# A change to a kernel

A Trainium2 kernel in raw Bass. Each change is traced through the code before it is run; then its result is given, and at the end why.

## The inputs

From the reference program:

~~~python
kernel_name = 'mk_adaln_ffn_d2_seqx_r8_0f529c'
~~~

The reference program's inputs, by name, type and shape:

~~~text
x: float32 [64, 32, 512]
itok_Bx16_0_63: int32 [64, 16]
itok_B_207_1644: int32 [64]
itok_B_0_7: int32 [64]
L0_cond_Wq: float32 [4096, 512]
L0_cond_Wk: float32 [1024, 512]
L0_cond_Wv: float32 [1024, 512]
L0_cond_Wo: float32 [512, 4096]
L0_cond_q_norm_w: float32 [128]
L0_cond_k_norm_w: float32 [128]
L0_cond_k_cache: float32 [64, 32, 8, 128]
L0_cond_v_cache: float32 [64, 32, 8, 128]
L0_ffn_kernel: int8 [32768]
L1_cond_W: float32 [512, 512]
L1_cond_Wr: float32 [8, 512]
L1_cond_A: float32 [8, 16, 512]
L1_cond_B: float32 [8, 512, 16]
L1_ffn_w_gate: float32 [256, 512]
L1_ffn_s_wgate: float32 [256]
L1_ffn_w_up: float32 [256, 512]
L1_ffn_s_wup: float32 [256]
L1_ffn_w_down: float32 [512, 256]
L1_ffn_s_wdown: float32 [512]
L1_ffn_inv_gate: float32 [512]
L1_ffn_inv_up: float32 [512]
L1_ffn_inv_inter: float32 [256]
~~~

## The kernel

This version passes the check below. Parts that the changes do not touch are left out, as marked.

~~~python
from contextlib import ExitStack
import numpy as np
import concourse.bass as bass
from concourse import mybir
F32 = mybir.dt.float32
F32R = mybir.dt.float32r
BF16 = mybir.dt.bfloat16
I32 = mybir.dt.int32
U32 = mybir.dt.uint32
I8 = mybir.dt.int8
ALU = mybir.AluOpType
ACT = mybir.ActivationFunctionType
AX = mybir.AxisListType
P = 128
BATCH, SEQ, HID = 64, 32, 512
D = 128
HQ, HK = 32, 8
REP = HQ // HK
PAGES, PSIZE, NPP = 64, 32, 16
CACHE = NPP * PSIZE
KEYS = CACHE + SEQ
TOKENS = BATCH * SEQ
TILES = TOKENS // P
BPT = P // SEQ
# ... lines 25 to 29 left out
FOLD = 64
# ... lines 31 to 33 left out
INTER = 256
# ... lines 35 to 39 left out
def wait(eng, sem, count):
    if isinstance(count, int) and count <= 0:
        return
    eng.wait_ge(sem, count)
# ... lines 44 to 51 left out
def pipeline(eng, groups, units, stages, peeled=1):
    for tile in range(peeled):
        lagged(tile, units, stages, tile == 0, False)
    with eng.Fori(peeled, groups) as tile:
        lagged(tile, units, stages, False, False)
    lagged(groups, units, stages, False, True)
# ... lines 58 to 60 left out
ROPED = 2 * UNITS_OF
BANKS = 4
# ... lines 63 to 73 left out
def projections_phase(nc, io, keep, dram, raw):
    with ExitStack() as ctx:
        def sb(name, shape, dt=F32):
            return ctx.enter_context(nc.sbuf_tensor(name, shape, dt))
        def ps(name, shape, dt=F32):
            return ctx.enter_context(nc.psum_tensor(name, shape, dt))
        def sem(name):
            return ctx.enter_context(nc.semaphore(name))
        ident, wo_folded = keep["ident"], keep["wo_folded"]
# ... lines 83 to 103 left out
        staged = keep["x_in"]
        seq_b_i = sb("seq_b_i", [BATCH, 1], I32)
        seq_b = sb("seq_b", [BATCH, 1])
        key_i = sb("key_i", [BATCH, KEYS], I32)
        mask = sb("mask_made", [BATCH, KEYS])
        seq_tok_i = sb("seq_tok_i", [P, TILES], I32)
        row_i = sb("row_i", [P, 1], I32)
        seq_tok = sb("seq_tok", [P, TILES])
# ... lines 112 to 118 stand in the diff
        turned = [ps(f"turned{i}", [P, 512]) for i in range(BANKS)]
        small_loaded = sem("p_small_loaded")
        ident_zero = sem("p_ident_zero")
        ident_made = sem("p_ident_made")
# ... lines 123 to 146 left out
        turned_done = sem("p_turned_done")
        turned_kept = sem("p_turned_kept")
        wo_loaded = [sem(f"p_wo_loaded{i}") for i in range(2)]
        wo_summed = sem("p_wo_summed")
# ... lines 151 to 160 stand in the diff
        RAW_FROM = 6 * UNITS_OF + 10
        def stores_before(u):
            turn = u // BANKS
            values = min(turn, ROPED // BANKS)
            return 16 * (values * BPT + (turn - values))
# ... lines 166 to 177 left out
        def _(sp):
            regs = [sp.alloc_register(f"p_page{i}") for i in range(NPP)]
            def load_chunk(chunk):
                wait(sp, w_lo_made, chunk + 1 - KT)
                sp.dma_start(w_raw[:, chunk % KT, :], io["w_turned"][chunk // KT][:, chunk % KT, :]).then_inc(w_loaded[chunk % KT], 16)
            def load_x(u):
# ... lines 184 to 186 left out
                sp.dma_start(x_raw[:, u % BANKS], io["x_turned"][u].rearrange("p (k t) -> p k t", k=KT)).then_inc(x_loaded[u % BANKS], 16)
# ... lines 188 to 190 left out
            def load_weights(u):
# ... lines 192 to 194 left out
            def load_wo(u):
# ... lines 196 to 199 left out
                sp.dma_start(wo_rows[:, h // 2 % 2, :, :], io["wo_turned"][:, h:h + 2, :]).then_inc(wo_loaded[h // 2 % 2], 16)
# ... lines 201 to 205 left out
            def store(u):
# ... lines 207 to 214 left out
                dst, at = (dram["k"][t], p - 2) if p < 4 else (dram["q"][t], p - 4)
# ... lines 216 to 241 left out
            def load_raw(u):
                i, at = divmod(u - RAW_FROM, 8)
                if at or not 0 <= i < RAW_LOADS:
                    return
                dst, name = ((raw["wide"], "wide_t"), (raw["gate_up"][:, 0], "gate_t"), (raw["gate_up"][:, 1], "up_t"), (raw["down"], "down_t"))[i]
# ... lines 247 to 249 left out
            sp.wait_ge(first_loaded, (2 * NPP + 4) * 16)
        @block.tensor
        def _(pe):
            def project(u):
# ... lines 254 to 265 left out
                for i, k in order:
                    if u == 0 and i == 0:
                        pe.wait_ge(w_lo_made, k + 1)
                    ins = nc.tensor.matmul(proj[u % BANKS][:, :], three[i][0][:, t, k, :], three[i][1][:, k, :],
                                           start=((i, k) == order[0]), stop=((i, k) == order[-1]))
                ins.then_inc(proj_done, 1)
            def turn_out(u):
# ... lines 273 to 279 left out
                for h in range(REP):
                    ins = nc.tensor.transpose(turned[u % BANKS][:, h * P:(h + 1) * P], roped[:, u % BANKS, h * P:(h + 1) * P], ident[:, :])
                ins.then_inc(turned_done, 1)
            in_steps([(project, 0), (turn_out, 3)])
        @block.scalar
        def _(act):
            act.dma_start(seq_tok_i[:, :], io["seqlens_by_row"]).then_inc(small_loaded, 16)
# ... lines 287 to 292 stand in the diff
                act.dma_start(keep["ffn_words"][a * FOLD:(a + 1) * FOLD, :], io["ffn"].rearrange("(p f) -> p f", p=FOLD)).then_inc(small_loaded, 16)
            act.wait_ge(zero_made, 1)
            nc.scalar.activation(eps[:, :], zero[:, :], ACT.Copy, bias=EPS).then_inc(eps_made, 1)
            def high_chunk(chunk):
# ... lines 297 to 303 left out
            def high_x(u):
                if u >= TILES:
# ... lines 306 to 339 left out
            def scale(u):
# ... lines 341 to 345 left out
                for h in range(REP):
                    part = roped[:, s, h * P:(h + 1) * P]
                    ins = nc.scalar.activation(part, part, ACT.Copy, scale=rstd[:, s, h:h + 1])
# ... lines 349 to 359 left out
        def _(dve):
# ... lines 361 to 380 left out
            def whole_turns():
                dve.wait_ge(angle_step, 4)
                nc.vector.tensor_scalar(turns, ang, float(1 / two_pi), ROUND_MAGIC, ALU.mult, ALU.add).then_inc(angle_step, 1)
            def unround():
                dve.wait_ge(angle_step, 5)
                nc.vector.tensor_scalar(turns, turns, -ROUND_MAGIC, None, ALU.add).then_inc(angle_step, 1)
            def reduce_first():
                dve.wait_ge(angle_step, 6)
                nc.vector.scalar_tensor_tensor(red, turns, -c1, ang, ALU.mult, ALU.add).then_inc(angle_step, 1)
            def reduce_second():
                dve.wait_ge(angle_step, 7)
                nc.vector.scalar_tensor_tensor(red, turns, -c2, red, ALU.mult, ALU.add).then_inc(angle_step, 1)
            def reduce_third():
                dve.wait_ge(angle_step, 8)
                nc.vector.scalar_tensor_tensor(red, turns, -c3, red, ALU.mult, ALU.add).then_inc(angle_step, 1)
            def find_wrap():
                dve.wait_ge(angle_step, 9)
                nc.vector.tensor_scalar(wrap, red, float(np.pi / 2), None, ALU.is_gt).then_inc(angle_step, 1)
            def wrap_back():
                dve.wait_ge(angle_step, 10)
                nc.vector.scalar_tensor_tensor(wrap, wrap, -two_pi, red, ALU.mult, ALU.add).then_inc(angle_step, 1)
            def wrap_shift():
                dve.wait_ge(angle_step, 11)
                nc.vector.tensor_scalar(wrap, wrap, float(np.pi / 2), pi, ALU.add, ALU.min).then_inc(angle_step, 1)
            def bound_sine():
                nc.vector.tensor_scalar(red, red, -pi, pi, ALU.max, ALU.min).then_inc(angle_step, 1)
            def bound_cosine():
                dve.wait_ge(angle_step, 12)
                nc.vector.tensor_scalar(wrap, wrap, -pi, None, ALU.max).then_inc(angle_step, 1)
            def swap_norms():
                for name in ("q", "k"):
                    nc.vector.tensor_scalar(swap[name][:, 0:half], norm[name][:, half:D], -1.0, None, ALU.mult)
                    ins = nc.vector.tensor_copy(swap[name][:, half:D], norm[name][:, 0:half])
                ins.then_inc(norms_swapped, 1)
            def mask_inputs():
                dve.wait_ge(keys_counted, 1)
                nc.vector.tensor_copy(seq_b[:, :], seq_b_i[:, :]).then_inc(mask_step, 1)
                nc.vector.tensor_copy(mask[:, :], key_i[:, :]).then_inc(mask_step, 1)
            def make_mask():
                dve.wait_ge(mask_step, 2)
# ... lines 421 to 428 stand in the diff
                    for one in once[at:at + 2]:
                        one()
            def low_chunk(chunk):
# ... lines 432 to 439 left out
            def low_x(u):
                if u >= TILES:
# ... lines 442 to 447 left out
            def rotate(u):
# ... lines 449 to 458 left out
                nc.vector.tensor_tensor(out, src, tab[:, slot, 0, :].unsqueeze(1).broadcast_to([P, REP, D]), ALU.mult).then_inc(straight_made, 1)
                for a in range(2):
# ... lines 461 to 463 left out
                    ins = nc.vector.tensor_tensor(o, i, t, ALU.mult)
                ins.then_inc(crossed_made, 1)
                nc.vector.tensor_reduce(sumsq[:, g, :], squares[:, slot, :].rearrange("p (h c) -> p h c", h=REP), AX.X, ALU.add).then_inc(summed, 1)
# ... lines 467 to 472 left out
            def sum_wo(u):
# ... lines 474 to 478 left out
                nc.vector.tensor_reduce(wo_folded[:, h, :], wo_rows[:, h // 2 % 2, h % 2, :].rearrange("p (a c) -> p c a", c=FOLD), AX.X, ALU.add)\
# ... lines 480 to 482 left out
        def _(pool):
            pool.memset(ident[:, :], 0.0).then_inc(ident_zero, 1)
            pool.iota(key_i[:, :], [[1, KEYS]], base=0, channel_multiplier=0).then_inc(keys_counted, 1)
# ... lines 486 to 491 stand in the diff
            pool.wait_ge(sines, 2)
            pool.wait_ge(norms_swapped, 1)
            def tables(u):
# ... lines 495 to 499 left out
                for i, (angle, weight) in enumerate(((cos, norm[which]), (sin, swap[which]))):
                    nc.gpsimd.tensor_tensor(tab[:, u % 2, i, :].rearrange("p (a c) -> p a c", a=2),
                                            angle[:, u % UNITS_OF, :].unsqueeze(1).broadcast_to([P, 2, D // 2]),
                                            weight[:, :].rearrange("p (a c) -> p a c", a=2), ALU.mult).then_inc(tables_made, 1)
            def add_parts(u):
# ... lines 505 to 510 left out
                nc.gpsimd.tensor_tensor(roped[:, u % BANKS, :], straight[:, slot, :], crossed[:, slot, :], ALU.add).then_inc(rotated, 1)
            in_steps([(tables, 0), (add_parts, 1)])
WIDE = HID + EXPERTS * RANK + EXPERTS
HALF_WIDE = WIDE // 2
LOW = 512 - HALF_WIDE
NARROW = LOW + HID
ROWS_AHEAD = 4
def layer_two_weights(nc, ctx, keep):
    def sb(name, shape, dt=F32):
        return ctx.enter_context(nc.sbuf_tensor(name, shape, dt))
    IT = INTER // P
    return {
        "wide_hi": sb("wide_hi", [P, KT, WIDE], F32R), "wide_lo": sb("wide_lo", [P, KT, WIDE], F32R),
# ... lines 524 to 530 stand in the diff
        "magic": sb("magic", [P, 1]), "minus_magic": sb("minus_magic", [P, 1]),
    }
def attention_phase(nc, io, keep, dram, w, raw):
    with ExitStack() as ctx:
        def sb(name, shape, dt=F32):
            return ctx.enter_context(nc.sbuf_tensor(name, shape, dt))
        def ps(name, shape, dt=F32):
            return ctx.enter_context(nc.psum_tensor(name, shape, dt))
        def sem(name):
            return ctx.enter_context(nc.semaphore(name))
        UNITS = BPT * HK
        CH = CACHE // P
        OG = 4
        LEFT = 9 * PSIZE
        FIRST = 512 - LEFT
        LAST = FIRST + KEYS
        SLOTS = 4
        SPLITS, KEYS_AHEAD, QUERIES_AHEAD = 2, 3, 4
# ... lines 549 to 551 left out
        ident = keep["ident"]
# ... lines 553 to 555 left out
        v_seq = keep["v_seq"] + [sb("v_seq1", [P, CH, HK * D])]
        mask = keep["mask_rows"] + [sb("mask_rows1", [P, KEYS])]
        v_new = keep["v_new"] + [sb(f"v_new{i}", [P, HK // OG * D]) for i in range(1, BPT)]
# ... lines 559 to 565 left out
        new_probs = sb("new_probs", [P, 2, OG, SEQ])
        tick = sb("tick", [P, 1])
        total = sb("total", [P, SLOTS])
        inverse = sb("inverse", [P, SLOTS])
# ... lines 570 to 575 stand in the diff
        new_t = ps("new_t", [P, QUADS, P])
        rows_set = sem("a_rows_set")
        k_loaded = [sem(f"a_k_loaded{i}") for i in range(2)]
        v_loaded = [sem(f"a_v_loaded{i}") for i in range(2)]
        v_new_loaded = [sem(f"a_v_new_loaded{i}") for i in range(BPT)]
# ... lines 581 to 594 left out
        pv_done = sem("a_pv_done")
# ... lines 596 to 625 left out
        def unit_count(tile, unit):
            return tile * UNITS + unit
        def loads_into(tile, unit):
            return tile * 2 + unit // HK // 2 + unit // HK % 2
        def first_sequence(tile, unit):
            return isinstance(tile, int) and tile * UNITS + unit == 0
# ... lines 632 to 638 left out
        def splits_ago(unit, k):
            at = split_count(0, unit) - k
# ... lines 641 to 646 left out
        def seq_of(tile, unit):
            return tile * BPT + unit // HK
        def last_visit(tile, unit):
            return isinstance(tile, int) and tile == TILES and unit == -1
        def heads_of(bank, b, half):
            dst = heads[:, :, :, b * SEQ:(b + 1) * SEQ].rearrange("p (n i) j t -> p n i j t", i=OG)[:, :, bank]
# ... lines 653 to 656 left out
        def _(sp):
            regs = [sp.alloc_register(f"sp_page{i}") for i in range(NPP)]
            def load_keys(tile, unit):
                if unit % HK or first_sequence(tile, unit):
                    return
                par = unit // HK % 2
                b = seq_of(tile, unit)
                wait(sp, masked, unit_count(tile, unit) - HK)
                if isinstance(tile, int) and (tile, unit) == (0, HK):
                    for g in range(BANKS):
                        sp.wait_ge(keep["stored"][g], 16 * (ROPED // BANKS * BPT + (STEPS - ROPED) // BANKS))
                b_at = bass.ds(b, 1)
                sp.dma_start(q_seq[par].rearrange("p h f -> p (h f)"),
                             dram["q"].rearrange("n b p f -> p (n b) f")[:, b_at, :].rearrange("p n f -> p (n f)")).then_inc(q_loaded[par], 16)
                sp.dma_start(k_seq[par][:, NPP].rearrange("p h t -> p (h t)"),
                             dram["k"].rearrange("n b p f -> p (n b) f")[:, b_at, :].rearrange("p n f -> p (n f)")).then_inc(k_loaded[par], 16)
                sp.dma_start(mask[par][:, :], dram["mask"][b_at, :].broadcast_to([P, KEYS])).then_inc(k_loaded[par], 16)
                sp.reg_load(regs, keep["pages"][0:1, bass.ds(b * NPP, NPP)])
                for j in range(NPP):
# ... lines 676 to 692 stand in the diff
                at = unit // HK % BPT
                b_at = bass.ds(seq_of(tile, unit), 1)
                wait(sp, pv_done, unit_count(tile, unit) - PAIR)
                sp.dma_start(v_new[at][:, :],
                             dram["v"].rearrange("b i t n d -> (i t) b (n d)")[:, b_at, :].rearrange("p b f -> p (b f)")).then_inc(v_new_loaded[at], 16)
            rows = [(w["s_down"][:, :], "s_wdown", scales_loaded), (w["s_gate_up"][:, 0, :], "s_wgate", scales_loaded),
                    (w["s_gate_up"][:, 1, :], "s_wup", scales_loaded), (w["lora_b"][:, :], "lora_t", lora_loaded),
                    (w["inv_gu"][:, 0, :], "inv_gate", rows_loaded), (w["inv_gu"][:, 1, :], "inv_up", rows_loaded),
                    (w["inv_inter"][:, :], "inv_inter", rows_loaded)]
# ... lines 702 to 708 stand in the diff
            def load_x(tile, unit):
# ... lines 710 to 722 stand in the diff
                par, h, slot = unit // HK % 2, unit % HK, unit // OG % 2
                first, last = group_heads(unit)
# ... lines 725 to 731 stand in the diff
        def _(dve):
            def make_constants(tile, unit):
                if not isinstance(tile, int) or tile:
                    return
                shape = [P, TILES, EXPERTS]
                if unit == UNITS - 3:
# ... lines 738 to 743 left out
                if unit == UNITS - 2:
# ... lines 745 to 750 left out
            def await_scores(tile, unit):
                par, n = unit // HK % 2, unit_count(tile, unit)
                if unit % HK == 0:
                    wait(dve, k_loaded[par], loads_into(tile, unit) * 16 * K_LOADS)
                dve.wait_ge(scores_done, n + 1)
                nc.vector.memset(tick[:, :], 0.0)
            def mask_and_max(tile, unit):
                par, s = unit // HK % 2, unit % SLOTS
                nc.vector.tensor_tensor_reduce(scored[:, unit % 2, :], scores[:, FIRST:LAST], mask[par][:, :],
                                               -SCALE, 3.0e38, ALU.add, ALU.min, top[:, s:s + 1]).then_inc(masked, 1)
# ... lines 761 to 764 left out
            def normalise(tile, unit):
# ... lines 766 to 768 left out
                nc.vector.tensor_scalar(probs[:, s, 0:CACHE], probs[:, s, 0:CACHE], inverse[:, s:s + 1], None, ALU.mult).then_inc(normed, 1)
            def low_keys(tile, unit):
                if not is_split(unit):
                    return
                par, h, slot = unit // HK % 2, unit % HK, split_slot(unit)
# ... lines 774 to 808 left out
        def _(act):
# ... lines 810 to 852 left out
            def keep_outs(bank):
                def keep(tile, unit):
# ... lines 855 to 863 left out
                    for half in range(2):
                        dst, src = heads_of(bank, unit // HK % BPT - 1 + half, half)
                        ins = nc.scalar.activation(dst, src, ACT.Copy)
# ... lines 867 to 871 left out
            def keep_folded(tile, unit):
# ... lines 873 to 877 left out
                nc.scalar.activation(keep["folded"][:, bass.ds(t, 1), :], new_t[:, 0:1, :], ACT.Copy).then_inc(folded_kept, 1)
# ... lines 879 to 881 left out
        def _(pe):
            def score(tile, unit):
                par, h, n = unit // HK % 2, unit % HK, unit_count(tile, unit)
                if h == 0:
                    wait(pe, k_loaded[par], loads_into(tile, unit) * 16 * K_LOADS)
                    wait(pe, q_loaded[par], loads_into(tile, unit) * 16)
                wait(pe, masked, n)
                if is_split(unit):
# ... lines 890 to 893 left out
                    for low, high in ((FIRST, 512), (512, LAST)):
                        for i, (a, ks) in enumerate(((0, k_lo), (1, k_hi), (0, k_hi))):
                            ins = nc.tensor.matmul(scores[:, low:high], queries[a], ks[:, slot, low - FIRST:high - FIRST], start=(i == 0), stop=(i == 2))
                    ins.then_inc(scores_done, 1)
                    return
                for low, high, first, last in ((FIRST, 512, 0, LEFT // PSIZE), (512, LAST, LEFT // PSIZE, NPP + 1)):
                    ins = nc.tensor.matmul(scores[:, low:high].rearrange("p (j t) -> p j t", t=PSIZE), q_seq[par][:, h, :],
                                           k_seq[par][:, first:last, h, :], start=True, stop=True)
                ins.then_inc(scores_done, 1)
            def turn_probs(tile, unit):
                n, s = unit_count(tile, unit), unit % SLOTS
                pe.wait_ge(normed, n + 1)
                wait(pe, cached_kept, n)
                for c in range(CH):
                    ins = nc.tensor.transpose(cached_t[:, c, :], probs[:, s, c * P:(c + 1) * P], ident[:, :])
                ins.then_inc(cached_turned, 1)
                if unit % OG == OG - 1:
                    wait(pe, new_kept, group_count(tile, unit))
                    if unit % UNITS == 2 * OG - 1:
                        wait(pe, folded_kept, tile + unit // UNITS)
                    nc.tensor.transpose(new_t[:, unit // OG % QUADS, :], new_probs[:, unit // OG % 2].rearrange("p u t -> p (u t)"), ident[:, :])\
                        .then_inc(new_turned, 1)
            def weigh_values(tile, unit):
# ... lines 917 to 923 stand in the diff
                for c in range(CH):
                    ins = nc.tensor.matmul(outs[:, i, quad * P:(quad + 1) * P], v_seq[par][:, c, h * D:(h + 1) * D], probs_t[:, unit % 2, c, :],
                                           start=(c == 0 and quad == 0), stop=False)
                if unit % PAIR == PAIR - 1:
                    last = unit // HK % BPT
                    for at in (last - 1, last):
                        wait(pe, v_new_loaded[at], (tile + unit // UNITS + (1 if at else 0)) * 16)
                    pe.wait_ge(new_kept, group_count(tile, unit) + 1)
                    for quad in range(QUADS):
                        at, pair = last - 1 + quad // 2, quad % 2
                        for i in range(OG):
                            rows = slice(i * SEQ, (i + 1) * SEQ)
                            ins = nc.tensor.matmul(outs[:, i, quad * P:(quad + 1) * P], v_new[at][rows, pair * D:(pair + 1) * D],
                                                   new_probs_t[rows, quad, :], start=False, stop=(quad == QUADS - 1))
                ins.then_inc(pv_done, 1)
            def project(tile, unit):
# ... lines 940 to 942 left out
                pe.wait_ge(outs_kept, (t + 1) * (UNITS // PAIR) * OG)
                wait(pe, new_kept, new_turned_by(t))
                for h in range(HQ):
                    low = h % 2 * FOLD
                    ins = nc.tensor.matmul(new_t[low:low + FOLD, 0, :], wo_folded[:, h, :], heads[:, h // REP, h % REP, :],
                                           start=(h < 2), stop=(h >= HQ - 2))
                ins.then_inc(folded_done, 1)
            def new_turned_by(t):
                quads = (t + 1) * (UNITS // OG)
                return TILES * (UNITS // OG) if isinstance(t, int) and t == TILES - 1 else quads + 1
            pipeline(pe, TILES, UNITS, [(score, HK), (project, HK + 8), (turn_probs, HK + 3), (weigh_values, HK + 4)])
def layer_two_buffers(nc, ctx):
    def sb(name, shape, dt=F32):
        return ctx.enter_context(nc.sbuf_tensor(name, shape, dt))
    ER = EXPERTS * RANK
    IT = INTER // P
    UNROLL = ROWS_AHEAD
    return {
        "x1": sb("x1", [P, 2 * UNROLL, HID]),
        "x_hi": sb("x1_hi", [P, 2, KT, P], F32R),
        "x_lo": sb("x1_lo", [P, 2, KT, P], F32R),
        "logits": sb("logits", [P, 2, EXPERTS]),
        "best": sb("best", [P, 2, 8]),
        "best_at": sb("best_at", [P, 2, 8], U32),
        "best_f": sb("best_f", [P, 2, 2]),
# ... lines 968 to 972 left out
        "x2": sb("x2", [P, 2, HID], BF16),
        "smooth": sb("smooth", [P, 2, 2, HID]),
        "peak": sb("peak", [P, UNROLL, 2]),
        "x_scale": sb("x_scale", [P, UNROLL, 2]),
        "x_rate": sb("x_rate", [P, UNROLL, 2]),
# ... lines 978 to 985 left out
        "i_scale": sb("i_scale", [P, UNROLL, 1]),
# ... lines 987 to 990 left out
def layer_two_phase(nc, io, keep, w, work):
    with ExitStack() as ctx:
        def sb(name, shape, dt=F32):
            return ctx.enter_context(nc.sbuf_tensor(name, shape, dt))
        def ps(name, shape, dt=F32):
            return ctx.enter_context(nc.psum_tensor(name, shape, dt))
        def sem(name):
            return ctx.enter_context(nc.semaphore(name))
        ER = EXPERTS * RANK
        IT = INTER // P
        UNROLL = ROWS_AHEAD
        ident = keep["ident"]
        wide_hi, wide_lo, gate_up_hi, gate_up_lo, down_hi, down_lo = (w[name] for name in
                                                                      ("wide_hi", "wide_lo", "gate_up_hi", "gate_up_lo", "down_hi", "down_lo"))
        lora_b, ffn, inv_gu, inv_inter = (w[name] for name in ("lora_b", "ffn", "inv_gu", "inv_inter"))
        bias, expert, magic, minus_magic = (w[name] for name in ("bias", "expert", "magic", "minus_magic"))
        x_in = keep["x_in"]
# ... lines 1008 to 1015 left out
        result = sb("result", [P, 2, HID])
        wide = ps("wide", [P, 2 * 512])
        outer = ps("outer", [P, 512])
        x_turned = ps("x_turned2", [P, 512])
# ... lines 1020 to 1022 left out
        down_out = ps("down_out", [P, 512])
# ... lines 1024 to 1028 left out
        x1_made = sem("l_x1_made")
# ... lines 1030 to 1077 left out
        def _(sp):
            x_dram = io["x"].rearrange("(n p) d -> p n d", p=P)
            out_dram = io["out"].rearrange("(n p) d -> p n d", p=P)
            def load(n):
# ... lines 1082 to 1084 left out
                sp.wait_ge(x1_made, n + 1 - UNROLL)
                sp.dma_start(x_in[:, u, :], x_dram[:, bass.ds(n, 1), :].rearrange("p n d -> p (n d)")).then_inc(x_loaded[u], 16)
            def store(n):
                b = n % 2
                sp.wait_ge(result_made, n + 1)
                sp.dma_start(out_dram[:, bass.ds(n, 1), :].rearrange("p n d -> p (n d)"), result[:, b, :]).then_inc(stored[b], 16)
            in_order([(load, 0), (store, 4)])
            for b in range(2):
                sp.wait_ge(stored[b], TILES // 2 * 16)
        @block.tensor
        def _(pe):
            def add_ffn(n):
                b = n % 2
                wait(pe, x1_made, n)
                wait(pe, f_lo_made, n - 1)
                nc.tensor.matmul(outer[:, :], keep["folded_lo"][:, b, :], ffn[:, :], start=True, stop=False)
                nc.tensor.matmul(outer[:, :], keep["folded_hi"][:, b, :], ffn[:, :], start=False, stop=True).then_inc(ffn_done, 1)
            def turn_x(n):
                u = n % UNROLL
                pe.wait_ge(x1_made, n + 1)
                wait(pe, x_lo_made, n)
                for k in range(KT):
                    ins = nc.tensor.transpose(x_turned[:, k * P:(k + 1) * P], x1[:, n % (2 * UNROLL), k * P:(k + 1) * P], ident[:, :])
                ins.then_inc(x1_turned, 1)
            def three_passes(out, b, low):
                passes = [(x_hi, wide_lo), (x_lo, wide_hi), (x_hi, wide_hi)]
                for i, (xs, ws) in enumerate(passes):
                    for k in range(KT):
                        ins = nc.tensor.matmul(out, xs[:, b, k, :], ws[:, k, low:low + HALF_WIDE],
                                               start=(i == 0 and k == 0), stop=(i == 2 and k == KT - 1))
                return ins
# ... lines 1116 to 1122 left out
            def turn_hidden(n):
# ... lines 1124 to 1126 left out
                nc.tensor.transpose(gate_turned_in[:, 0:P], hidden[:, b, :], ident[:, :]).then_inc(hidden_turned, 1)
# ... lines 1128 to 1133 left out
            def turn_quant(which):
                bank, done = ((gate_turned_in, gate_turned), (up_turned_in, up_turned))[which]
                def turn_one(n):
# ... lines 1137 to 1142 left out
                    for k in range(KT):
                        ins = nc.tensor.transpose(bank[:, k * P:(k + 1) * P], quant[:, b, which, k * P:(k + 1) * P], ident[:, :])
                    ins.then_inc(done, 1)
                return turn_one
            def gate_or_up(which):
                def product(n):
# ... lines 1149 to 1151 left out
                    for i, part in enumerate((gate_up_lo, gate_up_hi)):
                        for k in range(KT):
                            ins = nc.tensor.matmul(gate_up[:, which * INTER:(which + 1) * INTER], quant_t[:, b, which, k, :],
# ... lines 1155 to 1157 left out
            def turn_inter(n):
# ... lines 1159 to 1166 left out
                for k in range(IT):
                    ins = nc.tensor.transpose(gate_turned_in[:, k * P:(k + 1) * P], i_quant[:, b, k * P:(k + 1) * P], ident[:, :])
# ... lines 1169 to 1181 left out
        def _(act):
# ... lines 1183 to 1224 left out
            def gate_sigmoid(n):
# ... lines 1226 to 1228 left out
                nc.scalar.activation(sigmoid[:, b, :], gate_up[:, 0:INTER], ACT.Sigmoid, scale=x_scale[:, u, 0:1]).then_inc(sigmoid_made, 1)
            def keep_inter(n):
# ... lines 1231 to 1233 left out
                nc.scalar.activation(i_quant_t[:, b, :, :], gate_turned_in[:, 0:INTER].rearrange("p (k c) -> p k c", k=IT), ACT.Identity,
                                     bias=minus_magic[:, 0:1]).then_inc(i_kept, 1)
            in_order([(high_folded, 0), (keep_inter, 4), (round_x(0), 2), (weigh_best, 1), (round_x(1), 2), (keep_quant(0), 2), (keep_hidden, 1), (split_x, 0),
                      (keep_quant(1), 2), (to_bf16, 1), (gate_sigmoid, 2)])
        @block.vector
        def _(dve):
            def make_x1(n):
                u = n % UNROLL
                wait(dve, x_loaded[u], n // UNROLL * 16)
                dve.wait_ge(ffn_done, n + 1)
                nc.vector.tensor_tensor(x1[:, n % (2 * UNROLL), :], outer[:, :], x_in[:, u, :], ALU.add).then_inc(x1_made, 1)
            def split_x(n):
                b = n % 2
                dve.wait_ge(x_hi_made, n + 1)
                nc.vector.tensor_tensor(x_lo[:, b, :, :], x_turned[:, :].rearrange("p (k c) -> p k c", k=KT),
                                        x_hi[:, b, :, :].bitcast(F32), ALU.subtract).then_inc(x_lo_made, 1)
            def bias_logits(n):
                b = n % 2
                dve.wait_ge(narrow_done, n + 1)
                nc.vector.tensor_tensor(logits[:, b, :].unsqueeze(1), wide[:, NARROW + ER:NARROW + ER + EXPERTS].unsqueeze(1),
                                        bias[:, bass.ds(n, 1), :], ALU.add).then_inc(logits_made, 1)
# ... lines 1255 to 1269 left out
            def pick(n):
# ... lines 1271 to 1273 left out
                for i in range(2):
                    ins = nc.vector.tensor_scalar(picks[:, b, i, :], expert[:, :], best_f[:, b, i:i + 1], weight[:, b, i:i + 1], ALU.is_equal, ALU.mult)
                ins.then_inc(picked, 1)
            def add_picks(n):
                b = n % 2
                dve.wait_ge(picked, n + 1)
                nc.vector.tensor_tensor(gates[:, b, :], picks[:, b, 0, :], picks[:, b, 1, :], ALU.add).then_inc(gates_made, 1)
# ... lines 1281 to 1336 left out
            def smooth_inter(n):
                b = n % 2
                dve.wait_ge(inter_clipped, n + 1)
                nc.vector.tensor_tensor(i_smooth[:, b, :], inter_b[:, b, :], inv_inter[:, :], ALU.mult).then_inc(inter_smoothed, 1)
# ... lines 1341 to 1344 left out
            def step_inter(n):
                u = n % UNROLL
                dve.wait_ge(inter_peaked, n + 1)
                nc.vector.tensor_scalar(i_scale[:, u, :], i_peak[:, u, :], 1.0 / QMAX, 1e-8, ALU.mult, ALU.max).then_inc(inter_scaled, 1)
            def rate_inter(n):
                u = n % UNROLL
                dve.wait_ge(inter_scaled, n + 1)
                nc.vector.reciprocal(i_rate[:, u, :], i_scale[:, u, :]).then_inc(inter_rated, 1)
            def round_inter(n):
                u, b = n % UNROLL, n % 2
                dve.wait_ge(inter_rated, n + 1)
                nc.vector.tensor_scalar(i_smooth[:, b, :], i_smooth[:, b, :], i_rate[:, u, 0:1], QMAX, ALU.mult, ALU.min).then_inc(inter_rounded, 1)
            def quantise_inter(n):
                b = n % 2
                dve.wait_ge(inter_rounded, n + 1)
                wait(dve, i_turned, n - 1)
                nc.vector.tensor_scalar(i_quant[:, b, :], i_smooth[:, b, :], -QMAX, ROUND_MAGIC, ALU.max, ALU.add).then_inc(i_quant_made, 1)
            def add_down(n):
                u, b = n % UNROLL, n % 2
                dve.wait_ge(down_done, n + 1)
                wait(dve, stored[b], n // 2 * 16)
                nc.vector.scalar_tensor_tensor(result[:, b, :], down_out[:, :], i_scale[:, u, 0:1], x1[:, n % (2 * UNROLL), :], ALU.mult, ALU.add)\
                    .then_inc(result_made, 1)
            in_order([
                (smooth_for_gate, 2), (smooth_for_up, 2), (peak_x(0), 2), (make_silu, 3), (scale_x(0), 2), (peak_x(1), 2), (rate_x(0), 2), (times_up, 3),
                (bias_logits, 1), (await_logits, 1), (scale_x(1), 2), (take_best, 1), (make_x1, 0), (await_best, 1), (rate_x(1), 2), (find_best, 1),
                (clip_quant(0), 2), (cast_best, 1), (clip_inter, 3), (pick, 1), (clip_quant(1), 2), (add_picks, 1), (smooth_inter, 3), (gate_hidden, 1),
                (peak_inter, 3), (add_down, 4), (step_inter, 3), (rate_inter, 3), (round_inter, 3), (split_x, 0), (quantise_inter, 3)])
        @block.gpsimd
# ... lines 1374 to 1381 left out
def build_program(nc, io):
    dram = {
        "mask": nc.dram_tensor("mask_rows_kept", (BATCH, KEYS), F32).ap(),
        "q": nc.dram_tensor("q_kept", (TILES, BPT, P, HK * P), F32).ap(),
        "k": nc.dram_tensor("k_kept", (TILES, BPT, P, HK * SEQ), F32).ap(),
        "v": nc.dram_tensor("v_kept", (BATCH, HPH, SEQ, HALVES, D), F32).ap(),
    }
    with ExitStack() as ctx:
        def sb(on, name, shape, dt=F32):
            return on.enter_context(nc.sbuf_tensor(name, shape, dt))
        keep = {
            "ident": sb(ctx, "ident", [P, P]),
            "folded": sb(ctx, "folded_out", [P, TILES, P]),
            "x_in": sb(ctx, "x_in", [P, ROWS_AHEAD, HID]),
            "ffn_words": sb(ctx, "ffn_words", [2 * FOLD, HID // 4], I32),
            "folded_hi": sb(ctx, "folded_hi", [P, 2, P], F32R),
            "folded_lo": sb(ctx, "folded_lo", [P, 2, P], F32R),
        }
        with ExitStack() as later:
            work = layer_two_buffers(nc, later)
        with nc.sbuf_tensor("w_early", [P, 2, KT, 512], F32R) as w_early:
# ... lines 1403 to 1409 stand in the diff
            "v_seq": [sb(ctx, "v_seq0", [P, CACHE // P, HK * D])],
# ... lines 1411 to 1418 stand in the diff
        attention_phase(nc, io, keep, dram, w, raw)
        layer_two_phase(nc, io, keep, w, work)
INPUTS = {
    "table": "itok_Bx16_0_63", "seqlens": "itok_B_207_1644",
    "q_norm": "L0_cond_q_norm_w", "k_norm": "L0_cond_k_norm_w", "v_cache": "L0_cond_v_cache",
    "ffn": "L0_ffn_kernel", "s_wgate": "L1_ffn_s_wgate", "s_wup": "L1_ffn_s_wup", "s_wdown": "L1_ffn_s_wdown",
    "inv_gate": "L1_ffn_inv_gate", "inv_up": "L1_ffn_inv_up", "inv_inter": "L1_ffn_inv_inter",
}
def kernel(**inputs):
    import numpy as _np
# ... lines 1429 to 1431 left out
    def by_row(per_sequence):
        return _np.repeat(per_sequence.reshape(TILES, BPT).T, SEQ, axis=0)
    data = {name: _np.asarray(inputs[source]) for name, source in INPUTS.items()}
    data["x"] = _np.asarray(inputs["x"]).reshape(TOKENS, HID)
    data["seqlens_by_row"] = by_row(data["seqlens"])
    data["languages_by_row"] = by_row(_np.asarray(inputs["itok_B_0_7"]))
    data["x_turned"] = data["x"].reshape(TILES, P, KT, P).transpose(0, 3, 2, 1).reshape(TILES, P, HID)
    w_all = _np.concatenate([_np.asarray(inputs[f"L0_cond_W{name}"]) for name in "vkq"], axis=0)
# ... lines 1440 to 1445 stand in the diff
                                      _np.asarray(inputs["L1_cond_Wr"]).T], axis=1)
    data["lora_t"] = _np.asarray(inputs["L1_cond_B"]).transpose(0, 2, 1).reshape(EXPERTS * RANK, HID)
    data["gate_t"] = _np.asarray(inputs["L1_ffn_w_gate"]).T
    data["up_t"] = _np.asarray(inputs["L1_ffn_w_up"]).T
    data["down_t"] = _np.asarray(inputs["L1_ffn_w_down"]).T
    nc = _bacc.Bacc("TRN2", target_bir_lowering=False, num_devices=1, dynamic_dma_scratch_size=4096)
    arrays, io = {}, {}
    for name, array in data.items():
        arrays[f"in_{name}"] = _np.ascontiguousarray(array)
        io[name] = nc.dram_tensor(f"in_{name}", array.shape, _mybir.dt.from_np(array.dtype), kind="ExternalInput").ap()
    io["out"] = nc.dram_tensor("out", (TOKENS, HID), _mybir.dt.float32, kind="ExternalOutput").ap()
    build_program(nc, io)
    r = _run(nc, [arrays], core_ids=[0])
    return r.results[0]["out"].reshape(BATCH, SEQ, HID)
~~~

## The check

Each version is built for the chip and then run in the instruction-level simulator with its race detector on. The run must end, and the outputs must be finite and agree with the reference within bounds. A version can fail by a data race, a semaphore race, a deadlock, NaN or inf, wrong values, a read of memory that it has not written, or a refusal by the build. The simulator fills memory that was never written with NaN and refuses most reads of bytes that still belong to an earlier tile.

## Change 1, to the kernel above

~~~diff
--- before.py
+++ after.py
@@ -112,7 +112,12 @@
         row_f = sb("row_f", [P, 1])
         pos = sb("pos", [P, TILES])
         inv = sb("inv", [P, D // 2])
+        page_i = sb("page_i", [P, BATCH * (CACHE // P)], I32)
+        page_f = sb("page_f", [P, BATCH * (CACHE // P)])
+        slot_i = sb("slot_i", [P, 1], I32)
+        slot_f = sb("slot_f", [P, 1])
         zero = sb("zero", [P, 1])
+        value_rows = keep["value_rows"]
         table = lambda buffer: buffer[:, 0:2, :].rearrange("p a (b c) -> p (a b) c", c=D // 2)
         ang, turns, red, wrap = table(straight), table(squares), table(crossed), table(roped)
         proj = [ps(f"proj{i}", [P, 512]) for i in range(BANKS)]
@@ -151,10 +156,12 @@
         stored = keep["stored"]
         zero_made = sem("p_zero_made")
         eps_made = sem("p_eps_made")
+        slots_counted = sem("p_slots_counted")
+        rows_step = sem("p_rows_step")
         raw_loaded = sem("p_raw_loaded")
         first_loaded = sem("p_first_loaded")
         block = ctx.enter_context(nc.Block())
-        SMALL_LOADS = 8
+        SMALL_LOADS = 9
         RAW_LOADS = 4
         ANGLE_STEPS = 14
         LAST = (BLOCKS - 1) * UNITS_OF
@@ -287,6 +294,7 @@
             act.dma_start(inv[:, :], io["inv_freq"].partition_broadcast(P)).then_inc(small_loaded, 16)
             act.dma_start(norm["q"][:, :], io["q_norm"].partition_broadcast(P)).then_inc(small_loaded, 16)
             act.dma_start(norm["k"][:, :], io["k_norm"].partition_broadcast(P)).then_inc(small_loaded, 16)
+            act.dma_start(page_i[:, :], io["pages_by_row"]).then_inc(small_loaded, 16)
             act.dma_start(seq_b_i[:, :], io["seqlens"].rearrange("(b one) -> b one", one=1)).then_inc(small_loaded, 16)
             act.dma_start(keep["pages"][:, :], io["table"].rearrange("(one b) n -> one (b n)", one=1)).then_inc(small_loaded, 16)
             for a in range(2):
@@ -421,8 +429,20 @@
                 nc.vector.tensor_scalar(mask[:, 0:CACHE], mask[:, 0:CACHE], seq_b[:, 0:1], MASKED, ALU.is_ge, ALU.mult).then_inc(mask_step, 1)
                 nc.vector.memset(mask[:, CACHE:KEYS], 0.0).then_inc(mask_step, 1)
             nc.vector.memset(zero[:, :], 0.0).then_inc(zero_made, 1)
+            def turn_pages():
+                nc.vector.tensor_copy(page_f[:, :], page_i[:, :]).then_inc(rows_step, 1)
+            def count_slots():
+                dve.wait_ge(slots_counted, BPT)
+                nc.vector.tensor_copy(slot_f[:, :], slot_i[:, :]).then_inc(rows_step, 1)
+            def row_numbers():
+                dve.wait_ge(rows_step, 2)
+                nc.vector.tensor_scalar(page_f[:, :], page_f[:, :], float(PSIZE), slot_f[:, 0:1], ALU.mult, ALU.add).then_inc(rows_step, 1)
+            def keep_rows():
+                dve.wait_ge(rows_step, 3)
+                nc.vector.memset(value_rows[:, BATCH * (CACHE // P):], 0)
+                nc.vector.tensor_copy(value_rows[:, 0:BATCH * (CACHE // P)], page_f[:, :])
             once = [count_seq, count_rows, place, angles, whole_turns, unround, reduce_first, reduce_second, reduce_third,
-                    find_wrap, wrap_back, wrap_shift, bound_sine, bound_cosine, swap_norms, mask_inputs, make_mask]
+                    find_wrap, wrap_back, wrap_shift, bound_sine, bound_cosine, swap_norms, mask_inputs, make_mask, turn_pages, count_slots, row_numbers, keep_rows]
             def prepare(u):
                 at = 2 * (u - UNITS_OF)
                 if at >= 0:
@@ -486,6 +506,9 @@
             for b in range(BPT):
                 pool.iota(row_i[b * SEQ:(b + 1) * SEQ, :], [[0, 1]], base=0, channel_multiplier=1).then_inc(rows_counted, 1)
                 pool.wait_ge(rows_counted, b + 1)
+            for g in range(BPT):
+                pool.iota(slot_i[g * PSIZE:(g + 1) * PSIZE, :], [[0, 1]], base=0, channel_multiplier=1).then_inc(slots_counted, 1)
+                pool.wait_ge(slots_counted, g + 1)
             pool.wait_ge(ident_zero, 1)
             pool.affine_select(out=ident[:, :], in_=ident[:, :], compare_op=ALU.not_equal, fill=1.0,
                                base=0, pattern=[[-1, P]], channel_multiplier=1).then_inc(ident_made, 1)
@@ -524,7 +547,7 @@
         "gate_up_hi": sb("gate_up_hi", [P, 2, KT, INTER], F32R), "gate_up_lo": sb("gate_up_lo", [P, 2, KT, INTER], F32R),
         "down_hi": sb("down_hi", [P, IT, HID], F32R), "down_lo": sb("down_lo", [P, IT, HID], F32R),
         "lora_b": sb("lora_b", [EXPERTS * RANK, HID]), "ffn": sb("ffn", [2 * FOLD, HID], F32R),
-        "inv_gu": sb("inv_gu", [P, 2, HID]), "inv_inter": sb("inv_inter_row", [P, INTER]),
+        "inv_gu": keep["inv_gu"], "inv_inter": sb("inv_inter_row", [P, INTER]),
         "s_gate_up": keep["x_in"][:, 1, :].rearrange("p (w c) -> p w c", w=2), "s_down": keep["x_in"][:, 0, :],
         "lang_i": sb("lang_i", [P, TILES], I32), "lang": sb("lang", [P, TILES]), "bias": sb("lang_bias", [P, TILES, EXPERTS]),
         "expert_i": sb("expert_i", [P, EXPERTS], I32), "expert": sb("expert_index", [P, EXPERTS]),
@@ -570,6 +593,8 @@
         probs_t = sb("probs_t", [P, 2, CH, P])
         new_probs_t = sb("new_probs_t", [P, QUADS, P])
         heads = keep["heads"]
+        value_rows = keep["value_rows"]
+        rows_now = sb("rows_now", [P, BPT, CH], U32)
         scores = ps("scores", [P, 2 * 512])
         cached_t = ps("cached_t", [P, CH, P])
         outs = ps("outs", [P, OG, 512])
@@ -676,17 +701,6 @@
                     page = sp.snap(regs[j], min_val=0, max_val=PAGES - 1)
                     sp.dma_start(k_seq[par][:, j].rearrange("p h t -> p (h t)"),
                                  io["k_turned"][bass.ds(page, 1), :, :].rearrange("a p f -> (a p) f")).then_inc(k_loaded[par], 16)
-            def load_values(tile, unit):
-                if unit % HK or first_sequence(tile, unit):
-                    return
-                par = unit // HK % 2
-                b = seq_of(tile, unit)
-                sp.reg_load(regs, keep["pages"][0:1, bass.ds(b * NPP, NPP)])
-                wait(sp, pv_done, unit_count(tile, unit) - HK)
-                for j in range(NPP):
-                    page = sp.snap(regs[j], min_val=0, max_val=PAGES - 1)
-                    sp.dma_start(v_seq[par][j % 4 * PSIZE:(j % 4 + 1) * PSIZE, j // 4, :],
-                                 io["v_cache"][bass.ds(page, 1), :, :, :].rearrange("a t h d -> (a t) (h d)")).then_inc(v_loaded[par], 16)
             def load_new_values(tile, unit):
                 if unit % HK or first_sequence(tile, unit):
                     return
@@ -702,7 +716,7 @@
             def load_weights(tile, unit):
                 if not isinstance(tile, int) or tile:
                     return
-                at = {HK + 1: 0, HK + 2: 1, HK + 3: 2, 2 * HK + 1: 3, 2 * HK + 2: 4, 3 * HK + 1: 5, 3 * HK + 2: 6}.get(unit)
+                at = {HK + 1: 0, HK + 2: 1, HK + 3: 2, 2 * HK + 1: 3, 2 * HK + 2: 6}.get(unit)
                 if at is not None:
                     dst, name, loaded = rows[at]
                     sp.dma_start(dst, io[name] if name == "lora_t" else io[name].partition_broadcast(P)).then_inc(loaded, 16)
@@ -710,13 +724,32 @@
                 if isinstance(tile, int) and tile == TILES and 0 <= unit + HK < ROWS_AHEAD:
                     n = unit + HK
                     sp.wait_ge(w_scaled, len(parts) - KT)
+                    if n < 2:
+                        dst, name, loaded = rows[4 + n]
+                        sp.dma_start(dst, io[name].partition_broadcast(P)).then_inc(loaded, 16)
                     sp.dma_start(keep["x_in"][:, n, :], io["x"][n * P:(n + 1) * P, :]).then_inc(x_loaded, 16)
-            pipeline(sp, TILES, UNITS, [(load_keys, 0), (load_new_values, 0), (load_weights, 0), (load_values, HK // 2), (load_x, HK)])
+            pipeline(sp, TILES, UNITS, [(load_keys, 0), (load_new_values, 0), (load_weights, 0), (load_x, HK)])
             sp.wait_ge(rows_loaded, 16 * 3)
             sp.wait_ge(x_loaded, 16 * ROWS_AHEAD)
         @block.gpsimd
         def _(pool):
             pool.iota(w["expert_i"][:, :], [[1, EXPERTS]], base=0, channel_multiplier=0).then_inc(experts_counted, 1)
+            nc.gpsimd.tensor_copy(rows_now[:, 1, :], value_rows[:, CH:2 * CH]).then_inc(rows_set, 1)
+            values = io["v_cache"].rearrange("a t h d -> (a t) (h d)")
+            def load_values(tile, unit):
+                if unit % HK:
+                    return
+                par = unit // HK % 2
+                b = seq_of(tile, unit)
+                at = unit // HK % BPT
+                if first_sequence(tile, unit):
+                    return
+                wait(pool, pv_done, unit_count(tile, unit) - HK)
+                pool.wait_ge(rows_set, b)
+                nc.gpsimd.tensor_copy(rows_now[:, (at + 1) % BPT, :], value_rows[:, bass.ds((b + 1) * CH, CH)]).then_inc(rows_set, 1)
+                for c in range(CH):
+                    nc.gpsimd.indirect_dma_start(v_seq[par][:, c, :], None, values,
+                                                 bass.IndirectOffsetOnAxis(rows_now[:, at, c:c + 1], 0)).then_inc(v_loaded[par], 16)
             def low_queries(tile, unit):
                 if unit % OG:
                     return
@@ -725,7 +758,7 @@
                 pool.wait_ge(q_hi_made, group_count(tile, unit) + 1)
                 nc.gpsimd.tensor_tensor(q_lo[:, slot, first:last, :], q_seq[par][:, h + first:h + last, :],
                                         q_hi[:, slot, first:last, :].bitcast(F32), ALU.subtract).then_inc(q_lo_made, 1)
-            pipeline(pool, TILES, UNITS, [(low_queries, HK - QUERIES_AHEAD)])
+            pipeline(pool, TILES, UNITS, [(low_queries, HK - QUERIES_AHEAD), (load_values, HK // 2)])
             pool.wait_ge(f_hi_made, 1)
             nc.gpsimd.tensor_tensor(keep["folded_lo"][:, :, :], keep["folded"][:, 0:2, :], keep["folded_hi"][:, :, :].bitcast(F32), ALU.subtract)
         @block.vector
@@ -917,7 +950,7 @@
                 par, h, n = unit // HK % 2, unit % HK, unit_count(tile, unit)
                 quad, i = unit // OG % QUADS, unit % OG
                 if h == 0:
-                    wait(pe, v_loaded[par], loads_into(tile, unit) * 16 * NPP)
+                    wait(pe, v_loaded[par], loads_into(tile, unit) * 16 * CH)
                 if quad == 0:
                     wait(pe, outs_kept, (pair_count(tile, unit) - 1) * OG + i + 1)
                 pe.wait_ge(cached_kept, n + 1)
@@ -1403,7 +1436,7 @@
             pass
         keep.update({
             "k_seq": [sb(ctx, "k_seq0", [P, NPP + 1, HK, PSIZE])],
-            "pages": sb(ctx, "pages", [1, BATCH * NPP], I32),
+            "inv_gu": sb(ctx, "inv_gu", [P, 2, HID]),
             "wo_folded": sb(ctx, "wo_folded", [P, HQ, FOLD]),
             "w_early": w_early,
             "q_seq": [sb(ctx, "q_seq0", [P, HK, P])],
@@ -1411,8 +1444,10 @@
             "mask_rows": [sb(ctx, "mask_rows0", [P, KEYS])],
             "v_new": [sb(ctx, "v_new0", [P, HALVES * D])],
             "heads": sb(ctx, "heads", [P, HK, REP, P]),
+            "value_rows": sb(ctx, "value_rows", [P, (BATCH + 1) * (CACHE // P)], U32),
             "stored": [ctx.enter_context(nc.semaphore(f"p_stored{i}")) for i in range(BANKS)],
         })
+        keep["pages"] = keep["inv_gu"][0:1, :, :].rearrange("p a c -> p (a c)").bitcast(I32)
         raw = raw_weights(keep)
         projections_phase(nc, io, keep, dram, raw)
         w = layer_two_weights(nc, ctx, keep)
@@ -1440,6 +1475,7 @@
     data["w_turned"] = w_all.reshape(BLOCKS, 512, KT, P).transpose(0, 3, 2, 1)
     data["wo_turned"] = _np.asarray(inputs["L0_cond_Wo"]).reshape(HID // FOLD, FOLD, HQ, D).transpose(3, 2, 0, 1).reshape(D, HQ, HID)
     data["k_turned"] = _np.asarray(inputs["L0_cond_k_cache"]).transpose(0, 3, 2, 1).reshape(PAGES, D, HK * PSIZE)
+    data["pages_by_row"] = _np.repeat(data["table"].reshape(BATCH, NPP // BPT, BPT).transpose(2, 0, 1).reshape(BPT, -1), PSIZE, axis=0)
     data["ffn"] = _np.ascontiguousarray(data["ffn"]).view(_np.int32)
     data["inv_freq"] = (_np.float32(1.0) / _np.float32(THETA) ** (_np.arange(0, D, 2, dtype=_np.float32) / _np.float32(D))).astype(_np.float32)
     data["wide_t"] = _np.concatenate([_np.asarray(inputs["L1_cond_W"]).T, _np.asarray(inputs["L1_cond_A"]).reshape(EXPERTS * RANK, HID).T,
~~~

### Trace

1. Hunks in order.
   - Projections: adds `page_i`, `page_f` (1024 B each), `slot_i`, `slot_f`, semaphores `p_slots_counted` and `p_rows_step`; `SMALL_LOADS` goes 8 to 9.
   - Scalar queue: one more load, `page_i`. Vector: `turn_pages`, `count_slots`, `row_numbers`, `keep_rows`. Pool: four iotas into `slot_i`.
   - `layer_two_weights`: `inv_gu` becomes `keep["inv_gu"]`.
   - Attention: adds `rows_now` [P,4,4] U32. SP's `load_values` is removed, with its pv_done wait. `load_weights` drops rows 4 and 5, and `load_x` issues them in the epilogue. Pool gets an indirect `load_values`. PE's v_loaded multiplier goes NPP to CH.
   - `build_program`: `pages` allocation becomes `inv_gu` [P,2,HID]; `value_rows` [P,260] U32 is added; `keep["pages"]` becomes a view of partition 0 of `inv_gu`.
   - Host: `pages_by_row`.

2. Are the row numbers the same as before? The old load put page j on partitions j%4*32 onward, chunk j//4. The host array gives row p, column b*4+c = table[b, 4c + p//32], shape 128 x 256. `row_numbers` makes page*32 + p%32, at most 2047, exact in fp32. `value_rows` column b*4+c is then a row of `(a t) (h d)`, and the destination row has HK*D = 1024 elements. The mapping agrees.

3. Is the preparation ordered? `count_slots` waits `slots_counted` 4, which the four iotas supply. `row_numbers` waits `rows_step` 2 (both copies), and `keep_rows` waits 3 (row_numbers). The memset covers columns 256..259 and the copy 0..255, which are disjoint. `turn_pages` has no wait of its own. The small_loaded wait is in left-out lines; with the constant at 9 and one more load the count moves by one on each side. Closed as far as printed.

4. Does Pool read `rows_now` before it is filled? The initial copy fills slot 1 and gives rows_set 1. b=1: wait 1, copy to slot 2 (count 2), gather from slot 1. b=2: wait 2, slot 3 filled, gather from 2. b=30: wait 30, slot (2+1)=3 filled, gather from slot 2. b=63: wait 63, copy columns 256..259 (the zeroed pad) into slot 0, gather from slot 3. Each wait equals the number of increments before it. `rows_set` already existed; any other user is in left-out lines.

5. Can a copy overwrite offsets that a gather still reads? At b the copied slot is that of b-3. The wait is pv_done >= 8b-8, so every unit of sequence b-2 and earlier is weighed. PE waited v_loaded for b-3 before weighing it. At b=4: pv_done >= 24, while sequence 1 ended at 16. The same wait frees v_seq[par], last used by b-2. It precedes the gathers, so the removed SP wait is replaced.

6. v_loaded count: four gathers per sequence, 16 each, and PE waits loads_into*16*CH. Sequence 1: loads_into(0,8) = 0+0+1 = 1, so 64, which equals 4*16. Sequence 2: loads_into(0,16) = 1, par 0, 64. Sequence 3: loads_into(0,24) = 1+1 = 2, 128. Sequence 0 is loaded in projections and waits 0. Matches.

7. Does Pool's new blocking form a cycle? At step n+4 Pool does `low_queries(n)`, then waits for pv_done n-8, which PE gives at step n+3 (lag 12, unit n-9). PE's score of n-5 there needs q_lo of group n-8, which Pool made at step n-4. Pool's later low_queries(n+4) is first needed by score(n+4) at step n+12. No cycle on the printed lines.

8. Are the pages intact while they are needed? The last reg_load is load_keys at tile 15, unit 24. The inv_gate and inv_up loads stand in the epilogue on the same SP, after w_scaled. 2*HID = 1024 words = BATCH*NPP. rows_loaded still gets three loads: row 6 at unit 18, rows 4 and 5 in the epilogue. Closed.

9. Space in projections: `pages` already reserved 4096 B on every partition, so the swap is neutral. Growth is about 2056 B of scratch plus 1040 B for `value_rows`. The total cannot be formed.

10. Where does `inv_gu` now live, and who else owns those bytes? `work = layer_two_buffers(nc, later)` allocates, then `later` closes. `w_early` then takes the same base and is released. `keep.update` allocates again from that base: `k_seq0` is 17*8*32*4 = 17408 B, so `inv_gu` occupies base+17408 to base+21504. The `work` buffers from the same base are `x1` 8*512*4 = 16384 B, `x_hi` 2*4*128*4 = 4096 B at 16384..20480, and `x_lo` 4096 B at 20480..24576. Hence `inv_gu` overlaps 3072 B of `x_hi` and the first 1024 B of `x_lo`.

11. Did this matter before? The old tenant was `pages`, dead once attention ended. The old `inv_gu` was allocated inside `layer_two_weights`, after all of `keep.update`, outside this place. The reuse was sound for `pages` but not for a tensor that layer two reads.

12. Layer two, n=0: the scalar engine's high part goes to `x_hi`, slot 0 at 16384..18432, and `split_x` writes `x_lo` slot 0 at 20480..22528. n=1: `x_hi` slot 1 is 18432..20480. Gate smoothing has lag 2, so it first reads `inv_gu` at step 2, after those writes. inv_gate is 17408..19456 and inv_up 19456..21504. Every column of inv_gate, and all of inv_up, is then a split of x1. No later DMA restores them, since both loads were issued at the end of attention.

13. Would an ordering fault be reported first? x_hi(n) follows make_x1(n) through turn_x, after smoothing n-2 on the in-order vector queue, and split_x(n) waits x_hi_made before smoothing n-1. That pair is ordered. x_lo followed by smooth_for_up is a same-engine write then read, and the smoothing waits are left out, so a race report stays possible. The bytes were written and are finite, so NaN is not expected.

14. Forecast: the gather, its counters and the pages view hold. The certain fault on every schedule is the overlap of step 10: layer two smooths by pieces of x1 in place of the inverse scales, giving finite, wrong outputs. A race report on the aliased bytes is the second candidate.

Verdict before the run: it gives wrong values (chance of passing: 6 in 100).

### Result

The version read memory that it had not written, or went out of bounds.

~~~text
RuntimeError: Attempt to read data for sbuf tensor inv_gu (id: 43) accessed memory that's potentially conflicting with
  - x1_hi (line 989, 
~~~

## Why change 1 failed

Another version passed the same check. Against the failing version (the hunks that bear on the fault; 3 others are left out):

~~~diff
--- before.py
+++ after.py
@@ -538,6 +538,7 @@
 LOW = 512 - HALF_WIDE
 NARROW = LOW + HID
 ROWS_AHEAD = 4
+X1_KEPT = 6
 def layer_two_weights(nc, ctx, keep):
     def sb(name, shape, dt=F32):
         return ctx.enter_context(nc.sbuf_tensor(name, shape, dt))
@@ -991,7 +992,7 @@
     IT = INTER // P
     UNROLL = ROWS_AHEAD
     return {
-        "x1": sb("x1", [P, 2 * UNROLL, HID]),
+        "x1": sb("x1", [P, X1_KEPT, HID]),
         "x_hi": sb("x1_hi", [P, 2, KT, P], F32R),
         "x_lo": sb("x1_lo", [P, 2, KT, P], F32R),
         "logits": sb("logits", [P, 2, EXPERTS]),
@@ -1425,6 +1426,7 @@
         keep = {
             "ident": sb(ctx, "ident", [P, P]),
             "folded": sb(ctx, "folded_out", [P, TILES, P]),
+            "inv_gu": sb(ctx, "inv_gu", [P, 2, HID]),
             "x_in": sb(ctx, "x_in", [P, ROWS_AHEAD, HID]),
             "ffn_words": sb(ctx, "ffn_words", [2 * FOLD, HID // 4], I32),
             "folded_hi": sb(ctx, "folded_hi", [P, 2, P], F32R),
@@ -1436,7 +1438,6 @@
             pass
         keep.update({
             "k_seq": [sb(ctx, "k_seq0", [P, NPP + 1, HK, PSIZE])],
-            "inv_gu": sb(ctx, "inv_gu", [P, 2, HID]),
             "wo_folded": sb(ctx, "wo_folded", [P, HQ, FOLD]),
             "w_early": w_early,
             "q_seq": [sb(ctx, "q_seq0", [P, HK, P])],
~~~

Layer two reads `inv_gu` from bytes it shares with its own work buffers. `layer_two_buffers(nc, later)` lays out `x1`, `x_hi` and the rest, then `later` closes, and `keep.update` allocates again from the same base. `k_seq0` takes 17*8*32*4 = 17408 B, so `inv_gu` lies at 17408 to 21504. `x1` takes 16384 B, so `x1_hi` lies at 16384 to 20480 and `x1_lo` from 20480.

SP loads the inverse scales there in the attention epilogue. Layer two then writes `x_hi`, and the smoothing, two steps behind, reads `inv_gu`. The message names `inv_gu` and `x1_hi`; the reading instruction is cut off, likely `smooth_for_gate`. The deciding rule is the stated check: most reads of bytes that still belong to an earlier tile are refused.

The repair allocates `inv_gu` in the first `keep` dict, ahead of `later`, and drops it from `keep.update`. That cures this overlap: the ranges of `inv_gu` and the work buffers become disjoint. `x1` with `X1_KEPT = 6` gives back the 4096 B, leaving `x1_hi` and `wo_folded` at their old addresses.

In the earlier passing kernel `pages` held this place and was dead before layer two, while `inv_gu` was allocated later in `layer_two_weights`. By the code's addresses a chip would smooth with pieces of x1: harm, not run.

The trace in hindsight. Steps 10 to 12 reach the cause, and their numbers recount correctly: 3072 B shared with `x_hi`, 1024 B with `x_lo`. The wrong step is 13, carried into 14. It asks only whether a race or NaN would be reported before wrong values, and answers "The bytes were written and are finite". It assumes the run goes on to the comparison of outputs.

The check's own text says the simulator refuses most reads of bytes that still belong to an earlier tile. Steps 10 to 12 had already shown a read under the name `inv_gu` of bytes last written under `x1_hi`, so the refusal at the first smoothing read comes before any output exists. "finite, wrong outputs" describes a chip, not this run.

The second candidate, a race on the aliased bytes, was not reported. The passing version does not have it, since the ranges no longer overlap. The gather, its counters and the page view in steps 2 to 8 recount as stated.

To carry over. When a tensor is moved into a region that reuses a closed allocation scope, add up the byte ranges and compare its last read with the first write of each buffer there. If the read comes under one name after a write under another, this simulator in most cases refuses it before wrong values can be compared.
